# A change to a kernel

A Trainium2 kernel in Tile for eight cores. Each change is traced through the code before it is run; then its result is given, and at the end why.

## The inputs

From the reference program:

~~~python
kernel_name = 'mk_adaln_attn_ffn_d1_seqx_r8_5ad9c4'
~~~

The reference program's inputs, by name, type and shape, before any split over the cores:

~~~text
x: bfloat16 [128, 32, 256]
cond_2048: bfloat16 [128, 256]
L0_cond_rms_weight: bfloat16 [256]
L0_cond_Wk: bfloat16 [256, 256]
L0_cond_Wo: bfloat16 [256, 256]
L0_cond_ln_gamma: bfloat16 [256]
L0_cond_ln_beta: bfloat16 [256]
L0_attn_W_attn: bfloat16 [256, 768]
L0_attn_b_attn: bfloat16 [768]
L0_attn_W_proj: bfloat16 [256, 256]
L0_attn_b_proj: bfloat16 [256]
L0_cond2_W_ih: bfloat16 [256, 768]
L0_cond2_W_hh: bfloat16 [256, 768]
L0_cond2_b_ih: bfloat16 [768]
L0_cond2_b_hh: bfloat16 [768]
L0_ffn_weight: bfloat16 [256, 256]
L0_ffn_scale_weight: bfloat16 [256]
L0_ffn_bias: bfloat16 [256]
~~~

## The kernel

This version passes the check below.

~~~python
import numpy as np
import ml_dtypes
from concourse import bass, mybir
BF = mybir.dt.bfloat16
F32 = mybir.dt.float32
AF = mybir.ActivationFunctionType
OP = mybir.AluOpType
AX = mybir.AxisListType
ROUNDS = [(0, 16), (16, 16)]
CHUNKS = [(0, 8), (8, 8), (16, 8), (24, 4), (28, 1), (29, 2), (31, 1)]
def input_shard_spec():
    return {"x": (("core_a", "core_b", "hbm"), None, None)}
def _pack(d):
    off, arrs, o = {}, [], 0
    for k, a in d.items():
        a = np.asarray(a, dtype=np.float32)
        off[k] = (o, a.shape[1])
        arrs.append(a)
        o += a.shape[1]
    return off, np.concatenate(arrs, axis=1)
def _consts():
    p = np.arange(128)[:, None]
    c = np.arange(512)[None, :]
    c32, c128 = c[:, :32], c[:, :128]
    first = {"BS": (p // 4 == c32), "I128": (p == c128)}
    key, m = p % 32, 2.0 ** (-(8.0 / 32) * 1)
    val = np.where(key <= c32, (key - c32) * m, -30000.0).astype(np.float32)
    hi = val.astype(ml_dtypes.bfloat16).astype(np.float32)
    sel = np.zeros((128, 4))
    sel[0, 0] = sel[0, 2] = sel[1, 2] = sel[0, 3] = 1.0
    sel[1, 1] = sel[1, 3] = 0.5
    second = {
        "TM": (p // 8 == c // 32),
        "I32R": (p % 32 == c128 % 32),
        "I32X": (p % 32 == c // 16),
        "G4": (p // 32 == c128 // 32),
        "ONE32": (p // 32 == c32 // 8),
        "BB": np.where(p < 32, hi, np.where((p < 64) & (key <= c32), val - hi, 0.0)),
        "SEL": sel,
        "FQ": (p // 64 == c32 // 16) & (p % 16 == c32 % 16),
    }
    f = {
        "GM": (p // 8 == c128 // 8),
        "MS": (p % 8 == c[:, :8]),
        "MH": np.where((p // 8) % 4 == c[:, :4], 8.0 ** -0.5, 0.0),
        "MR": (p // 32 == c[:, :4]),
        "MJ": ((p // 16) % 4 == c[:, :4]),
        "EPS": np.full((128, 1), 1e-6),
    }
    (o1, a1), (o2, a2), (o3, a3) = _pack(first), _pack(second), _pack(f)
    return o1, a1.astype(ml_dtypes.bfloat16), o2, a2.astype(ml_dtypes.bfloat16), o3, a3
def kernel(tc, ins, outs):
    nc = tc.nc
    out = outs[0]
    x, cond = ins["x"], ins["cond_2048"]
    o1, a1, o2, a2, o3, a3 = _consts()
    c1_d = nc.inline_tensor(a1, name="c_first")
    c2_d = nc.inline_tensor(a2, name="c_second")
    cf_d = nc.inline_tensor(a3, name="c_f32")
    ET = mybir.EngineType
    with (
        tc.sbuf_pool(name="w", bufs=1) as W,
        tc.sbuf_pool(name="st", bufs=2) as ST,
        tc.psum_pool(name="ps", bufs=1) as PS,
        tc.manual_schedule(engines={ET.PE, ET.Activation, ET.DVE, ET.Pool}),
    ):
        def bank(i, shape=(128, 512), dt=F32):
            return PS.tile(list(shape), dt, tag="b%d" % i, name="b%d" % i)
        def mm(o, l, r, start, stop=True, tp=None):
            nc.tensor.matmul(o, l, r, start=start, stop=stop, skip_group_check=True, tile_position=tp)
        xt = W.tile([128, 4, 256], BF, name="xt")
        c1 = W.tile([128, a1.shape[1]], BF, name="c1")
        c2 = W.tile([128, a2.shape[1]], BF, name="c2")
        cf = W.tile([128, a3.shape[1]], F32, name="cf")
        wk = W.tile([128, 2, 256], BF, name="wk")
        wo = W.tile([128, 2, 256], BF, name="wo")
        watt = W.tile([128, 2, 768], BF, name="watt")
        wproj = W.tile([128, 2, 256], BF, name="wproj")
        wih = W.tile([128, 2, 768], BF, name="wih")
        whh = W.tile([128, 2, 768], BF, name="whh")
        wff = W.tile([128, 2, 256], BF, name="wff")
        wrow = W.tile([2, 128], BF, name="wrow")
        qrow = W.tile([2, 128], BF, name="qrow")
        vrow = W.tile([14, 128], BF, name="vrow")
        brow = W.tile([128, 768], BF, name="brow")
        frow = W.tile([128, 256], BF, name="frow")
        h0r = W.tile([16, 256], BF, name="h0r")
        def wview(n):
            return ins[n].rearrange("(k p) n -> p k n", p=128)
        def rows(n):
            return ins[n].rearrange("(n p) -> n p", p=128)
        def row(n):
            return ins[n].rearrange("(o n) -> o n", o=1)
        zt = W.tile([128, 512], BF, name="zt")
        nc.vector.memset(zt[:], 0.0)
        nc.sync.dma_start(out=xt[:], in_=x.rearrange("(g b) t e -> (b t) g e", g=4))
        nc.scalar.dma_start(out=c1[:], in_=c1_d[:, :])
        nc.sync.dma_start(out=wk[:], in_=wview("L0_cond_Wk"))
        nc.gpsimd.dma_start(out=wrow[:], in_=rows("L0_cond_rms_weight"))
        nc.gpsimd.dma_start(out=qrow[:], in_=cond[1:2, :].rearrange("o (n p) -> (o n) p", p=128))
        nc.sync.dma_start(out=cf[:], in_=cf_d[:, :])
        nc.scalar.preload_act_table_set("natural_log_exp_and_others")
        nc.sync.dma_start(out=wo[:], in_=wview("L0_cond_Wo"))
        nc.sync.dma_start(out=c2[:], in_=c2_d[:, :])
        nc.sync.dma_start(out=watt[:], in_=wview("L0_attn_W_attn"))
        for i, (n, k) in enumerate((("L0_cond_ln_gamma", 2), ("L0_cond_ln_beta", 2), ("L0_attn_b_attn", 6),
                                    ("L0_attn_b_proj", 2), ("L0_ffn_scale_weight", 2))):
            o = (0, 2, 4, 10, 12)[i]
            nc.gpsimd.dma_start(out=vrow[o:o + k, :], in_=rows(n))
        for i in range(4):
            nc.vector.memset(brow[:, i * 192:(i + 1) * 192], 0.0)
        nc.vector.memset(frow[:], 0.0)
        RR = [W.tile([128, 32], F32, name="R%d" % i) for i in range(4)]
        for r in RR:
            nc.vector.memset(r[:], 0.0)
        nc.sync.dma_start(out=wproj[:], in_=wview("L0_attn_W_proj"))
        nc.sync.dma_start(out=wih[:], in_=wview("L0_cond2_W_ih"))
        nc.sync.dma_start(out=whh[:], in_=wview("L0_cond2_W_hh"))
        nc.gpsimd.dma_start(out=wff[:], in_=wview("L0_ffn_weight"))
        nc.sync.dma_start(out=brow[0:1, :], in_=row("L0_cond2_b_ih"))
        nc.sync.dma_start(out=brow[1:2, :], in_=row("L0_cond2_b_hh"))
        nc.sync.dma_start(out=frow[0:1, :], in_=row("L0_ffn_bias"))
        pid = nc.sync.partition_id()
        nc.sync.dma_start(out=h0r[:], in_=cond[bass.ds(pid * 16, 16), :])
        def C(k):
            src, (o, n) = (c1, o1[k]) if k in o1 else (c2, o2[k])
            return src[:, o:o + n]
        def Cf(k):
            o, n = o3[k]
            return cf[:, o:o + n]
        I128 = C("I128")
        wb = bank(3)
        def warm(n, cols=512):
            for _ in range(n):
                mm(wb[:, 0:cols], zt[:, 0:128], zt[:, 0:cols], start=True)
        whq = W.tile([128, 2, 768], BF, name="whq")
        whn = W.tile([128, 2, 768], BF, name="whn")
        wfs = W.tile([128, 2, 256], BF, name="wfs")
        for dst, gate, f in ((whq, 0, 0.25), (whq, 1, 0.5), (whq, 2, 0.125), (whn, 0, -0.5), (whn, 2, -0.25)):
            gs = slice(gate * 256, gate * 256 + 256)
            nc.gpsimd.tensor_scalar(dst[:, :, gs], whh[:, :, gs], f, 1.0, op0=OP.mult, op1=OP.mult)
        warm(99, 32)
        brp = [bank(kk) for kk in range(2)]
        for kk in range(2):
            for g in range(4):
                mm(brp[kk][:, g * 32: g * 32 + 32],
                   xt[:, g, kk * 128:(kk + 1) * 128], C("BS"), start=(g == 0))
        brT = W.tile([128, 2, 128], BF, name="brT")
        nc.vector.tensor_copy(brT[:, 0, :], brp[0][:, 0:128])
        nc.scalar.copy(brT[:, 1, :], brp[1][:, 0:128])
        wkT = W.tile([128, 2, 256], BF, name="wkT")
        woT = W.tile([128, 2, 256], BF, name="woT")
        def transpose_w(src, tags):
            tps = [bank(tag, (128, 1024), BF) for tag in tags]
            for hk in range(2):
                for ok in range(2):
                    nc.tensor.transpose(tps[hk][:, ok * 128: ok * 128 + 128],
                                        src[:, ok, hk * 128:(hk + 1) * 128], I128)
            return tps
        tpw = transpose_w(wk, (7, 6))
        nc.vector.tensor_copy(wkT[:, 0, :], tpw[0][:, 0:256])
        nc.scalar.copy(wkT[:, 1, :], tpw[1][:, 0:256])
        wqr = W.tile([2, 128], BF, name="wqr")
        nc.vector.tensor_mul(wqr[:], wrow[:], qrow[:])
        kp = bank(1)
        for kk in range(2):
            mm(kp[:, 0:256], brT[:, kk, :], wkT[:, kk, :], start=(kk == 0))
        sq = W.tile([128, 256], BF, name="sq")
        ssq = W.tile([128, 1], F32, name="ssq")
        nc.scalar.activation(sq[:], kp[:, 0:256], AF.Square, accum_out=ssq[:])
        wqp = bank(5, (128, 1024), BF)
        nc.tensor.transpose(wqp[:, 0:2], wqr[:], I128[:2, :2])
        wq = W.tile([128, 2], BF, name="wq")
        nc.vector.tensor_copy(wq[:], wqp[:, 0:2])
        vv = bank(5)
        for hk in range(2):
            for ok in range(2):
                mm(vv[:, hk:hk + 1], wk[:, ok, hk * 128:(hk + 1) * 128], wq[:, ok:ok + 1],
                   start=(hk == 0 and ok == 0))
        vvs = W.tile([128, 2], BF, name="vvs")
        nc.vector.tensor_copy(vvs[:], vv[:, 0:2])
        for kk in range(2):
            mm(vv[:, 8:9], brT[:, kk, :], vvs[:, kk:kk + 1], start=False)
        tpo = transpose_w(wo, (4, 0))
        num = W.tile([128, 1], F32, name="num")
        nc.vector.tensor_copy(num[:], vv[:, 8:9])
        lr = W.tile([128, 1], F32, name="lr")
        rr = W.tile([128, 1], F32, name="rr")
        nc.scalar.activation(lr[:], ssq[:], AF.Ln, scale=1.0 / 256, bias=Cf("EPS"))
        nc.scalar.activation(rr[:], lr[:], AF.Exp, scale=-0.5)
        sr = W.tile([128, 8], F32, name="sr")
        nc.vector.tensor_scalar(sr[:], Cf("MS"), rr[:], num[:], op0=OP.mult, op1=OP.mult)
        sc = W.tile([128, 1], F32, name="sc")
        nc.vector.tensor_mul(sc[:], rr[:], num[:])
        nc.scalar.copy(woT[:, 0, :], tpo[0][:, 0:256])
        nc.vector.tensor_copy(woT[:, 1, :], tpo[1][:, 0:256])
        sp = bank(1)
        mm(sp[:, 0:8], Cf("GM"), sr[:], start=True)
        bwp = bank(2)
        for kk in range(2):
            mm(bwp[:, 0:256], brT[:, kk, :], woT[:, kk, :], start=(kk == 0))
        nm = W.tile([128, 1], F32, name="nm")
        nc.vector.tensor_reduce(nm[:], sp[:, 0:8], axis=AX.X, op=OP.max, negate=True)
        ee = W.tile([128, 8], F32, name="ee")
        den = W.tile([128, 1], F32, name="den")
        es = W.tile([128, 1], F32, name="es")
        nc.scalar.activation(ee[:], sp[:, 0:8], AF.Exp, bias=nm[:], accum_out=den[:])
        nc.scalar.activation(es[:], sc[:], AF.Exp, bias=nm[:])
        brWo = W.tile([128, 256], BF, name="brWo")
        nc.vector.tensor_copy(brWo[:], bwp[:, 0:256])
        xp = [bank(4 + g) for g in range(4)]
        for g in range(4):
            mm(xp[g][:, 0:256], I128, xt[:, g, :], start=True)
        rden = W.tile([128, 1], F32, name="rden")
        nc.vector.reciprocal(rden[:], den[:])
        brWoS = W.tile([128, 256], BF, name="brWoS")
        nc.vector.tensor_scalar(brWoS[:], brWo[:], es[:], rden[:], op0=OP.mult, op1=OP.mult)
        TM = C("TM")
        mv = W.tile([128, 4, 2], F32, name="mv")
        bs = W.tile([128, 4, 6], F32, name="bs")
        lv = W.tile([128, 4], F32, name="lv")
        rs = W.tile([128, 4], F32, name="rs")
        nmr = W.tile([128, 4], F32, name="nmr")
        xh = W.tile([128, 4, 256], BF, name="xh")
        for g in range(4):
            mm(xp[g][:, 0:256], TM[:, g * 128:(g + 1) * 128], brWoS[:], start=False)
        vp = bank(2, (128, 1024), BF)
        nc.tensor.transpose(vp[:, 0:14], vrow[:], I128[:14, :14])
        warm(4)
        def rstd(p):
            s = slice(2 * p, 2 * p + 2)
            nc.scalar.activation(lv[:, s], mv[:, s, 1], AF.Ln, bias=Cf("EPS"))
            nc.scalar.activation(rs[:, s], lv[:, s], AF.Exp, scale=-0.5)
        def nmr_dve(g):
            s = slice(g, g + 1)
            nc.vector.scalar_tensor_tensor(nmr[:, s], mv[:, g, 0:1], -1.0, rs[:, s], op0=OP.mult, op1=OP.mult)
        def xh_act(g):
            s = slice(g, g + 1)
            nc.scalar.activation(xh[:, g, :], xp[g][:, 0:256], AF.Identity, bias=nmr[:, s], scale=rs[:, s])
        def xh_dve(g):
            s = slice(g, g + 1)
            nc.vector.tensor_scalar(xh[:, g, :], xp[g][:, 0:256], mv[:, g, 0:1], rs[:, s], op0=OP.subtract, op1=OP.mult)
        tpk = {}
        def xh_tr(g):
            h, o = g // 2, (g % 2) * 128
            for kk in range(2):
                if (h, kk) not in tpk:
                    tpk[h, kk] = bank(2 * h + kk, (128, 1024), BF)
                nc.tensor.transpose(tpk[h, kk][:, o:o + 128], xh[:, g, kk * 128:(kk + 1) * 128], I128)
        x1T = W.tile([128, 2, 512], BF, name="x1T")
        vc = W.tile([128, 14], F32, name="vc")
        gam, bet = vc[:, 0:2], vc[:, 2:4]
        def x1_half(h):
            cs = slice(h * 256, h * 256 + 256)
            nc.scalar.activation(x1T[:, 0, cs], tpk[h, 0][:, 0:256], AF.Identity, bias=bet[:, 0:1], scale=gam[:, 0:1])
            nc.vector.tensor_scalar(x1T[:, 1, cs], tpk[h, 1][:, 0:256], gam[:, 1:2], bet[:, 1:2], op0=OP.mult, op1=OP.add)
        def bst(g):
            nc.vector.bn_stats(bs[:, g, :], xp[g][:, 0:256])
        def bag(g):
            nc.vector.bn_aggr(mv[:, g, :], bs[:, g, :])
        bv = W.tile([128, 2], BF, name="bv")
        bp = W.tile([128, 2], F32, name="bp")
        bst(0)
        bst(1)
        bag(0)
        nc.vector.tensor_copy(vc[:], vp[:, 0:14])
        bag(1)
        rstd(0)
        bst(2)
        bst(3)
        nc.vector.tensor_copy(bv[:], vc[:, 8:10])
        nmr_dve(0)
        bag(2)
        bag(3)
        xh_act(0)
        xh_dve(1)
        misc = bank(2)
        for ok in range(2):
            for ik in range(2):
                mm(misc[:, ok:ok + 1], wproj[:, ik, ok * 128:ok * 128 + 128], bv[:, ik:ik + 1],
                   start=(ok == 0 and ik == 0))
        xh_tr(0)
        xh_tr(1)
        rstd(1)
        nc.vector.tensor_add(bp[:], misc[:, 0:2], vc[:, 10:12])
        nmr_dve(3)
        xh_dve(2)
        xh_act(3)
        x1_half(0)
        xh_tr(2)
        xh_tr(3)
        x1_half(1)
        qT = W.tile([128, 2, 512], BF, name="qT")
        kT = W.tile([128, 2, 512], BF, name="kT")
        kbd = W.tile([128, 2, 16, 4, 32], BF, name="kbd")
        pk0, pq0 = [bank(4), bank(0)], [bank(6), bank(1)]
        pk1, pq1 = bank(5), bank(7)
        def qk_mm(dst, off, h, start):
            cs = slice(h * 256, h * 256 + 256)
            for kk in range(2):
                mm(dst, watt[:, kk, off:off + 128], x1T[:, kk, cs], start=(kk == 0 and start))
        for h in range(2):
            qk_mm(pk0[h][:, 0:256], 256, h, True)
            qk_mm(pq0[h][:, 0:256], 0, h, True)
        for d, o in ((pk1, 384), (pq1, 128)):
            for h in range(2):
                qk_mm(d[:, h * 256:h * 256 + 256], o, h, h == 0)
        h0 = W.tile([128, 2, 16], BF, name="h0")
        h0q = W.tile([128, 2, 16], BF, name="h0q")
        for h in range(2):
            cs = slice(h * 256, h * 256 + 256)
            nc.scalar.activation(kT[:, 0, cs], pk0[h][:, 0:256], AF.Identity, bias=vc[:, 6:7])
            nc.vector.tensor_scalar(qT[:, 0, cs], pq0[h][:, 0:256], vc[:, 4:5], None, op0=OP.add)
        nc.scalar.activation(kT[:, 1, :], pk1[:], AF.Identity, bias=vc[:, 7:8])
        def h0_mm(bk):
            hp = bank(bk, (128, 1024), BF)
            for kk in range(2):
                nc.tensor.transpose(hp[:, kk * 16:kk * 16 + 16], h0r[:, kk * 128:(kk + 1) * 128], I128[:16, :16])
            return hp
        def h0_e(hp):
            v = hp[:, 0:32].rearrange("p (k b) -> p k b", k=2)
            nc.scalar.activation(h0[:], v, AF.Copy, scale=2.0)
            nc.scalar.activation(h0q[:], v, AF.Copy, scale=4.0)
        def kexp(hf, h, eng):
            src = kT[:, hf, :].rearrange("p (b k) -> p b k", k=32)
            if eng == "p":
                nc.gpsimd.tensor_scalar(kbd[:, hf, :, h, :], src, Cf("MH")[:, h:h + 1], 1.0, op0=OP.mult, op1=OP.mult)
            else:
                nc.vector.tensor_scalar(kbd[:, hf, :, h, :], src, Cf("MH")[:, h:h + 1], None, op0=OP.mult)
        qx = [W.tile([128, 32, 4, nq], BF, name="qx%d" % r) for r, (q0, nq) in enumerate(ROUNDS)]
        def qexp(r, hfs=(0, 1), eng="v", js=range(4)):
            q0, nq = ROUNDS[r]
            lo, hi = hfs[0] * 16, hfs[-1] * 16 + 16
            for j in js:
                src = qT[:].rearrange("p f (b q) -> p (f b) q", q=32)[:, lo:hi, q0:q0 + nq]
                if eng == "s":
                    nc.scalar.activation(qx[r][:, lo:hi, j, :], src, AF.Copy, scale=Cf("MR")[:, j:j + 1])
                elif eng == "p":
                    nc.gpsimd.tensor_scalar(qx[r][:, lo:hi, j, :], src, Cf("MR")[:, j:j + 1], 1.0, op0=OP.mult, op1=OP.mult)
                else:
                    nc.vector.tensor_scalar(qx[r][:, lo:hi, j, :], src, Cf("MR")[:, j:j + 1], None, op0=OP.mult)
        for h in range(4):
            kexp(0, h, "v" if h < 3 else "p")
        qexp(0, (0,), "v", (0, 1))
        qexp(0, (0,), "p", (2,))
        qexp(0, (0,), "s", (3,))
        kexp(1, 2, "p")
        kexp(1, 3, "p")
        kexp(1, 0, "v")
        kexp(1, 1, "v")
        vcm = W.tile([128, 1024], BF, name="vcm")
        vbd = W.tile([128, 128, 4, 8], BF, name="vbd")
        def v_proj(g):
            pv = bank(4 + g)
            for bb in range(8):
                b = g * 8 + bb
                for kk in range(2):
                    for r in range(4):
                        wv = watt[:, kk, 512:768].rearrange("p (j h d) -> p j h d", h=4, d=8)[:, :, r, :]
                        mm(pv[32 * r:32 * r + 32, bb * 64:bb * 64 + 64],
                           x1T[:, kk, b * 32:b * 32 + 32], wv, start=(bb == 0 and kk == 0), tp=(0, 32 * r))
            return pv
        def v_evac(g, pv):
            nc.scalar.copy(vcm[:, g * 512:(g + 1) * 512], pv[:])
        def vmask(g, r, eng):
            src = vcm[:, g * 512:(g + 1) * 512].rearrange("p (u d) -> p u d", d=8)
            dst = vbd[:, g * 64:(g + 1) * 64, r, :]
            if eng == "s":
                nc.scalar.activation(dst, src, AF.Copy, scale=Cf("MR")[:, r:r + 1])
            elif eng == "v":
                nc.vector.tensor_scalar(dst, src, Cf("MR")[:, r:r + 1], None, op0=OP.mult)
            else:
                nc.gpsimd.tensor_scalar(dst, src, Cf("MR")[:, r:r + 1], 1.0, op0=OP.mult, op1=OP.mult)
        I32R, I32X = C("I32R"), C("I32X")
        P = [W.tile([128, 32, 4, nq], BF, name="P%d" % r) for r, (q0, nq) in enumerate(ROUNDS)]
        Pf = [p[:].rearrange("p f j q -> p (f j q)") for p in P]
        S, dgs, mxs = {}, {}, {}
        def s_bias(r, i, bk):
            q0, nq = ROUNDS[r]
            S[r, i] = bank(bk)
            mm(S[r, i][:].rearrange("p (f q) -> p f q", q=nq), I32R,
               C("BB")[:, q0:q0 + nq].unsqueeze(1).to_broadcast([128, 512 // nq, nq]), start=True)
        def s_mm(r, i):
            q0, nq = ROUNDS[r]
            n = 4 * nq
            for k in range(512 // n):
                f = i * (512 // n) + k
                mm(S[r, i][:, k * n:(k + 1) * n], kbd[:, f // 16, f % 16, :, :].rearrange("p h k -> p (h k)"),
                   qx[r][:, f, :, :].rearrange("p j q -> p (j q)"), start=False)
        def smax(r, i, part=None):
            if (r, i) not in mxs:
                mxs[r, i] = W.tile([128, 16], BF, name="mx%d%d" % (r, i))
            gs = slice(0, 16) if part is None else slice(part * 8, part * 8 + 8)
            nc.vector.tensor_reduce(mxs[r, i][:, gs], S[r, i][:].rearrange("p (b q) -> p b q", q=32)[:, gs, :],
                                    axis=AX.X, op=OP.max, apply_transpose=True, negate=True)
        def sdg(r, i, eng):
            dg = ST.tile([128, 32, 16], BF, name="dg", bufs=4)
            (nc.gpsimd if eng == "p" else nc.vector).tensor_tensor(
                dg[:], mxs[r, i][:].unsqueeze(1).to_broadcast([128, 32, 16]),
                I32X.rearrange("p (q b) -> p q b", b=16), op=OP.mult)
            dgs[r, i] = dg
        def g4(r, i):
            mm(S[r, i][:].rearrange("p (b q) -> p b q", q=32), C("G4"),
               dgs[r, i][:].rearrange("p q b -> p b q"), start=False)
        def pexp(r, i):
            nc.scalar.activation(Pf[r][:, i * 512:(i + 1) * 512], S[r, i][:], AF.Exp)
        wfT = W.tile([128, 2, 256], BF, name="wfT")
        wfq = W.tile([128, 2, 256], BF, name="wfq")
        wfn = W.tile([128, 2, 256], BF, name="wfn")
        attnT = [W.tile([128, 2, 16 * nq], BF, name="attnT%d" % r) for r, (q0, nq) in enumerate(ROUNDS)]
        xnT = W.tile([128, 2, 512], BF, name="xnT")
        AT, RI, SU_, PR = {}, {}, {}, {}
        def su_mm(r, hf, bk):
            q0, nq = ROUNDS[r]
            SU_[r, hf] = bank(bk)
            for j in range(4):
                mm(SU_[r, hf][32 * j:32 * j + 32, 0:16 * nq].rearrange("p (f q) -> p f q", q=nq), C("ONE32"),
                   P[r][:, hf * 16:hf * 16 + 16, j, :], start=True, tp=(0, 32 * j))
        def at_mm(r, hf, bk, bs_=range(16)):
            q0, nq = ROUNDS[r]
            shared = r == 1 and hf == 1
            if shared:
                AT[r, hf] = AT[r, 0][:, 256:512]
            elif bk is not None:
                AT[r, hf] = bank(bk)
            for b in bs_:
                for j in range(4):
                    u = b * 8 + hf * 4 + j
                    f = hf * 16 + b
                    mm(AT[r, hf][32 * j:32 * j + 32, b * nq:(b + 1) * nq],
                       vbd[:, u, :, :].rearrange("p h d -> p (h d)"),
                       P[r][:, f, j, :], start=(b == 0 and not shared), tp=(0, 32 * j))
        LS = {}
        def rinv_ln(r, hf):
            sl = SU_[r, hf][:, 0:16 * ROUNDS[r][1]]
            nc.scalar.activation(sl, sl, AF.Ln)
        def rinv_exp(r, hf):
            n = 16 * ROUNDS[r][1]
            RI[r, hf] = W.tile([128, n], F32, name="ri%d%d" % (r, hf))
            nc.scalar.activation(RI[r, hf][:], SU_[r, hf][:, 0:n], AF.Exp, scale=-1.0)
        RC, RP = {}, {}
        def sums(r, bk):
            nq = ROUNDS[r][1]
            RP[r] = bank(bk)
            for s in range(nq):
                mm(RP[r][:, s * 4:s * 4 + 4], Pf[r][:, s * 128:(s + 1) * 128],
                   C("G4").rearrange("p (h k) -> p h k", k=32)[:, :, 0], start=(s == 0))
        def recip(r, half):
            n = 4 * ROUNDS[r][1]
            if r not in RC:
                RC[r] = (W.tile([128, n], F32, name="rc%d" % r), W.tile([128, n // 4, 4, 4, 8], BF, name="rcx%d" % r))
            cs, ss = slice(half * n // 2, (half + 1) * n // 2), slice(half * n // 8, (half + 1) * n // 8)
            nc.vector.reciprocal(RC[r][0][:, cs], RP[r][:, cs])
            src = RC[r][0][:, cs].rearrange("p (s h) -> p s h", h=4).unsqueeze(3).to_broadcast([128, n // 8, 4, 8])
            for j in range(4):
                nc.gpsimd.tensor_scalar(RC[r][1][:, ss, j, :, :], src, Cf("MJ")[:, j:j + 1], 1.0, op0=OP.mult, op1=OP.mult)
        def spread(r, half, bk=None):
            nq = ROUNDS[r][1]
            if half == 0:
                RP[r, 0] = bank(bk)
            for s in range(half * nq // 2, (half + 1) * nq // 2):
                mm(RP[r, 0][:, s * 32:s * 32 + 32].rearrange("p (f q) -> p f q", q=nq),
                   RC[r][1][:, s].rearrange("p j h d -> p (j h d)"),
                   C("FQ").rearrange("p (f q) -> p f q", q=nq), start=(s == 0))
        def spread_e(r, hf):
            n = 16 * ROUNDS[r][1]
            RI[r, hf] = W.tile([128, n], F32, name="ri%d%d" % (r, hf))
            nc.scalar.copy(RI[r, hf][:], RP[r, 0][:, hf * n:(hf + 1) * n])
        def norm(r, hf):
            n = 16 * ROUNDS[r][1]
            nc.vector.tensor_tensor(attnT[r][:, hf, :], AT[r, hf][:, 0:n], RI[r, hf][:, 0:n], op=OP.mult)
        def proj_x(r, ok, bk=None):
            q0, nq = ROUNDS[r]
            n = 16 * nq
            PR[r, ok] = bank(bk)[:, 0:n]
            for g in range(4):
                mm(PR[r, ok][:, g * 4 * nq:(g + 1) * 4 * nq].rearrange("p (b t) -> p b t", t=nq),
                   xt[:, g, ok * 128:(ok + 1) * 128],
                   I128.rearrange("p (b t) -> p b t", t=32)[:, :, q0:q0 + nq], start=(g == 0))
        def proj_xx(r, bk):
            q0, nq = ROUNDS[r]
            n = 16 * nq
            tile = bank(bk)
            for ok in range(2):
                PR[r, ok] = tile[:, ok * n:(ok + 1) * n]
                for g in range(4):
                    mm(PR[r, ok][:, g * 4 * nq:(g + 1) * 4 * nq].rearrange("p (b t) -> p b t", t=nq),
                       xt[:, g, ok * 128:(ok + 1) * 128],
                       I128.rearrange("p (b t) -> p b t", t=32)[:, :, q0:q0 + nq], start=(g == 0 and ok == 0))
        def proj_w(r, ok, ik):
            mm(PR[r, ok], wproj[:, ik, ok * 128:(ok + 1) * 128], attnT[r][:, ik, :], start=False)
        def proj_e(r, ok, eng, lo=0, n=None):
            q0, nq = ROUNDS[r]
            n = nq if n is None else n
            dst = xnT[:, ok, (q0 + lo) * 16:(q0 + lo + n) * 16].rearrange("p (t b) -> p t b", b=16)
            src = PR[r, ok].rearrange("p (b t) -> p t b", t=nq)[:, lo:lo + n, :]
            if eng == "s":
                nc.scalar.activation(dst, src, AF.Identity, bias=bp[:, ok:ok + 1])
            else:
                nc.vector.tensor_scalar(dst, src, bp[:, ok:ok + 1], None, op0=OP.add)
        SEL = C("SEL")
        hs = W.tile([128, 2, 512], BF, name="hs")
        gbk = {}
        def ones(i, n):
            return SEL[:, i:i + 1].to_broadcast([128, n]).rearrange("p (s b) -> p s b", b=16)
        def r_bias(m, bk):
            gbk[0, m] = bank(bk)
            mm(gbk[0, m][:].rearrange("p (s b) -> p s b", b=16), brow[:, m * 128:m * 128 + 128], ones(2, 512), start=True)
        def r_x(s0, ns, kks=(0, 1), ms=(0, 1)):
            for m in ms:
                for kk in kks:
                    mm(gbk[0, m][:, s0 * 16:(s0 + ns) * 16], wih[:, kk, m * 128:m * 128 + 128],
                       xnT[:, kk, s0 * 16:(s0 + ns) * 16], start=False)
        def z_view(k, half):
            return gbk[1, k][:].rearrange("p (s m b) -> p s m b", m=2, b=16)[:, half * 8:half * 8 + 8]
        vb = W.tile([128, 6], F32, name="vb")
        def vb_mm(bk):
            tp = bank(bk)
            for m in range(2):
                mm(tp[:, m:m + 1], brow[:, 256 + m * 128:384 + m * 128], SEL[:, 2:3], start=(m == 0))
                mm(tp[:, 2 + 2 * m:4 + 2 * m], brow[:, 512 + m * 128:640 + m * 128], SEL[:, 1:4:2], start=False)
            return tp
        def copy(eng, dst, src):
            if eng == "s":
                nc.scalar.copy(dst, src)
            else:
                nc.vector.tensor_copy(dst, src)
        def z_seed(k, half, eng, bk=None):
            if bk is not None:
                gbk[1, k] = bank(bk)
            copy(eng, z_view(k, half), vb[:, 0:2].unsqueeze(1).unsqueeze(3).to_broadcast([128, 8, 2, 16]))
        def z_bias(k, half, start=False):
            for m in range(2):
                mm(z_view(k, half)[:, :, m, :], brow[:, 256 + m * 128:384 + m * 128], ones(2, 128), start=start and m == 0)
        def pair_seed(k, bk, ns, eng):
            gbk[2, k] = bank(bk)
            copy(eng, pair_view(k)[:, 0:ns],
                 vb[:, 2:6].rearrange("p (m two) -> p m two", two=2).unsqueeze(1).unsqueeze(3).to_broadcast([128, ns, 2, 16, 2]))
        def pair_bias(k, s0):
            n = (8 - s0) * 16
            for m in range(2):
                for two in range(2):
                    mm(pair_view(k)[:, s0:, m, :, two], brow[:, 512 + m * 128:640 + m * 128], ones((1, 3)[two], n), start=False)
        def z_x(t0, kks=(0, 1), n=8):
            v = gbk[1, (t0 // 8) % 2][:].rearrange("p (s m b) -> p s m b", m=2, b=16)
            s0 = (t0 // 16) * 8 + t0 % 8
            for m in range(2):
                for kk in kks:
                    mm(v[:, s0:s0 + n, m, :], wih[:, kk, 256 + m * 128:256 + m * 128 + 128],
                       xnT[:, kk, t0 * 16:(t0 + n) * 16].rearrange("p (s b) -> p s b", b=16), start=False)
        def pair_view(k):
            return gbk[2, k][:].rearrange("p (s m b two) -> p s m b two", m=2, b=16, two=2)
        def pair_x(k, kks=(0, 1), s0=0, n=8):
            for m in range(2):
                for kk in kks:
                    mm(pair_view(k)[:, s0:s0 + n, m, :, 1], wih[:, kk, 512 + m * 128:512 + m * 128 + 128],
                       xnT[:, kk, k * 128 + s0 * 16:k * 128 + (s0 + n) * 16].rearrange("p (s b) -> p s b", b=16),
                       start=False)
        pv0 = v_proj(0)
        nc.scalar.activation(qT[:, 1, :], pq1[:], AF.Identity, bias=vc[:, 5:6])
        for i in range(2):
            s_bias(0, i, i)
            s_mm(0, i)
        s_bias(0, 2, 2)
        pv1 = v_proj(1)
        qexp(0, (1,), "v", (0,))
        qexp(0, (1,), "s", (2, 3))
        smax(0, 0)
        qexp(0, (1,), "v", (1,))
        v_evac(0, pv0)
        v_evac(1, pv1)
        s_mm(0, 2)
        s_bias(0, 3, 3)
        s_mm(0, 3)
        sdg(0, 0, "p")
        smax(0, 1)
        for g in range(2):
            for r in range(4 if g == 0 else 1):
                vmask(g, r, "p")
        vmask(1, 3, "s")
        qexp(1, (1,), "p")
        g4(0, 0)
        pexp(0, 0)
        smax(0, 2)
        sdg(0, 1, "v")
        sdg(0, 2, "v")
        hp = h0_mm(4)
        h0_e(hp)
        vbp = vb_mm(6)
        nc.scalar.copy(vb[:], vbp[:, 0:6])
        g4(0, 1)
        pexp(0, 1)
        g4(0, 2)
        pexp(0, 2)
        smax(0, 3)
        sdg(0, 3, "v")
        r_bias(0, 7)
        s_bias(1, 1, 5)
        proj_x(0, 0, 6)
        g4(0, 3)
        pexp(0, 3)
        su_mm(0, 0, 0)
        rinv_ln(0, 0)
        rinv_exp(0, 0)
        qexp(1, (0,))
        vmask(1, 1, "v")
        vmask(1, 2, "v")
        s_bias(1, 0, 4)
        s_mm(1, 0)
        su_mm(0, 1, 2)
        rinv_ln(0, 1)
        rinv_exp(0, 1)
        nc.scalar.preload_act_table(AF.Tanh)
        at_mm(0, 0, 1)
        at_mm(0, 1, 3)
        smax(1, 0)
        sdg(1, 0, "p")
        r_bias(1, 0)
        norm(0, 0)
        proj_w(0, 0, 0)
        proj_x(0, 1, 1)
        proj_w(0, 1, 0)
        norm(0, 1)
        pair_seed(0, 3, 4, "v")
        proj_w(0, 0, 1)
        proj_w(0, 1, 1)
        s_mm(1, 1)
        gbk[1, 0] = bank(2)
        z_bias(0, 0, True)
        proj_e(0, 0, "v", 0, 4)
        proj_e(0, 1, "v", 0, 4)
        proj_e(0, 1, "s", 4, 12)
        smax(1, 1, 0)
        smax(1, 1, 1)
        sdg(1, 1, "p")
        for ok in range(2):
            nc.gpsimd.tensor_scalar(wfs[:, ok, :], wff[:, ok, :], vc[:, 12 + ok:13 + ok], 0.5, op0=OP.mult, op1=OP.mult)
        every = [W.tile([128, tn, 256], BF, name="every%d" % i) for i, (t0, tn) in enumerate(CHUNKS)]
        fbk = {}
        with tc.collective(replica_groups=[list(range(8))], shared_outs=[e[:] for e in every],
                           sems=len(CHUNKS)) as cc:
            fill = {e: {t: [] for t in range(34)} for e in "pav"}
            def at(e, t, f, *a):
                fill[e][t].append(lambda: f(*a))
            def run(e, t):
                for f in fill[e][t]:
                    f()
            def sch(t, p=(), act=(), v=()):
                for e, fs in (("p", p), ("a", act), ("v", v)):
                    for f, *args in fs:
                        at(e, t, f, *args)
            def keep(bk, n):
                mm(bank(bk)[:, 0:n], zt[:, 0:128], zt[:, 0:n], start=True)
            def keep_s(i, n):
                mm(S[1, i][:, 0:n], zt[:, 0:128], zt[:, 0:n], start=False)
            sch(0, [(s_bias, 1, 2, 1), (s_mm, 1, 2), (pair_bias, 0, 4)], [(proj_e, 0, 0, "s", 4, 12)], [(smax, 1, 2, 0)])
            sch(1, [(s_bias, 1, 3, 6), (s_mm, 1, 3), (z_x, 4, (0, 1), 4)], v=[(smax, 1, 2, 1), (sdg, 1, 2, "p")])
            sch(2, [(g4, 1, 0), (r_x, 4, 4), (pair_x, 0, (0, 1), 4, 4)], [(pexp, 1, 0)], [(smax, 1, 3, 0)])
            sch(3, [(g4, 1, 1), (at_mm, 1, 0, 4, range(7))], [(pexp, 1, 1)], [(smax, 1, 3, 1), (sdg, 1, 3, "p")])
            sch(4, [(at_mm, 1, 0, None, range(7, 9)), (g4, 1, 2), (keep, 5, 256)], [(pexp, 1, 2)])
            sch(5, [(at_mm, 1, 0, None, range(9, 12)), (g4, 1, 3), (keep, 5, 256)], [(pexp, 1, 3)], [(z_seed, 1, 0, "v", 1)])
            sch(6, [(sums, 1, 5), (keep_s, 3, 128), (z_x, 8)], [(pair_seed, 1, 6, 8, "s")], [(recip, 1, 0)])
            sch(7, [(pair_x, 1), (r_x, 8, 8)], v=[(recip, 1, 1)])
            sch(8, [(at_mm, 1, 0, None, range(12, 16)), (at_mm, 1, 1, None, range(8)), (z_bias, 0, 1)])
            sch(9, [(spread, 1, 0, 5), (at_mm, 1, 1, None, range(8, 16))], [(spread_e, 1, 0)], [(norm, 1, 0)])
            sch(10, [(spread, 1, 1), (proj_xx, 1, 3)], [(spread_e, 1, 1)], [(norm, 1, 1)])
            sch(11, [(proj_w, 1, 0, 0), (proj_w, 1, 1, 0)], [(pair_seed, 2, 5, 8, "s")])
            sch(12, [(proj_w, 1, 0, 1), (proj_w, 1, 1, 1)], [(proj_e, 1, 0, "s")])
            sch(13, [(pair_x, 2, (0,)), (z_x, 16, (0,))], [(proj_e, 1, 1, "s")])
            sch(14, [(pair_x, 2, (1,)), (z_x, 16, (1,))])
            sch(15, [(r_x, 16, 8)])
            sch(17, act=[(pair_seed, 3, 6, 8, "s")])
            sch(18, act=[(z_seed, 1, 1, "s")])
            sch(21, [(pair_x, 3)])
            sch(22, [(z_x, 24)])
            sch(23, [(r_x, 24, 8)])
            def wf_tr():
                fbk["w"] = transpose_w(wfs, (4, 3))
            def wf_e(k):
                nc.scalar.copy(wfT[:, k, :], fbk["w"][k][:, 0:256])
                nc.gpsimd.tensor_scalar(wfq[:, k, :], wfT[:, k, :], 0.5, 1.0, op0=OP.mult, op1=OP.mult)
                nc.gpsimd.tensor_scalar(wfn[:, k, :], wfT[:, k, :], -1.0, 1.0, op0=OP.mult, op1=OP.mult)
            at("p", 16, wf_tr)
            at("a", 16, wf_e, 0)
            at("a", 16, wf_e, 1)
            LAST = len(CHUNKS) - 1
            def halves(ci):
                rows_, fp = CHUNKS[ci][1] * 16, fbk[ci]
                if rows_ <= 32:
                    return [(fp[k % len(fp)][32 * k:32 * k + rows_, 0:128], slice(k * 128, k * 128 + 128), (0, 32 * k))
                            for k in range(2)]
                return [(fp[0][:rows_, 0:256], slice(0, 256), None)]
            def steps(ci):
                t0, tn = CHUNKS[ci]
                return slice(t0 * 16, (t0 + tn) * 16)
            def ffn_bias(ci, bks):
                nt = CHUNKS[ci][1] * 16
                fbk[ci] = [bank(bk) for bk in bks]
                for k, (fp, es, tp) in enumerate(halves(ci)):
                    mm(fp, SEL[:, 0:1].to_broadcast([128, nt]), frow[:, es], start=True, tp=tp)
            def ffn_x(ci):
                hv = halves(ci)
                for kk in range(2):
                    fp, _, tp = hv[kk % len(hv)]
                    mm(fp if tp else fp[:, kk * 128:kk * 128 + 128], xnT[:, kk, steps(ci)], I128, start=False, tp=tp)
            def ffn_mm(ci):
                for kk in range(2):
                    for fp, es, tp in halves(ci):
                        mm(fp, hs[:, kk, steps(ci)], wfT[:, kk, es], start=False, tp=tp)
            def ffn_out(ci):
                t0, tn = CHUNKS[ci]
                mine = W.tile([tn * 16, 256], BF, name="mine%d" % ci)
                for k, (fp, es, tp) in enumerate(halves(ci)):
                    copy("v" if ci == LAST and k == 0 else "s", mine[:, es], fp)
                inc = cc.remote_dma_broadcast_einops(every[ci][:], mine[:], remote_sem=cc.sems[ci],
                                                     repeat="R (t b) e -> S (R b) t e", sizes={"b": 16})
                cc.wait_inc(cc.sems[ci], inc, acquire=[every[ci][:]])
                nc.sync.dma_start(out=out[:, t0:t0 + tn, :], in_=every[ci][:])
            sch(17, [(ffn_bias, 0, (4,)), (ffn_x, 0)])
            sch(18, [(ffn_mm, 0)])
            sch(19, [(ffn_bias, 1, (3,)), (ffn_x, 1)], [(ffn_out, 0)])
            sch(20, [(ffn_mm, 1)], [(ffn_out, 1)])
            sch(24, [(ffn_bias, 2, (4,)), (ffn_x, 2)])
            sch(25, [(ffn_mm, 2)], [(ffn_out, 2)])
            sch(26, [(ffn_bias, 3, (3,)), (ffn_x, 3)])
            sch(27, [(ffn_bias, 4, (4,)), (ffn_x, 4)])
            sch(28, [(ffn_mm, 3)], [(ffn_out, 3)])
            sch(29, [(ffn_mm, 4), (ffn_bias, 5, (3,))], [(ffn_out, 4)])
            sch(30, [(ffn_x, 5), (ffn_bias, 6, (2, 5)), (ffn_x, 6)])
            sch(31, [(ffn_mm, 5)], [(ffn_out, 5)])
            hprev, qcur, nu = h0[:], h0q, None
            for t in range(32):
                rb, zb, pb = (gbk[0, 0], gbk[0, 1]), gbk[1, (t // 8) % 2], gbk[2, t // 8]
                zcol = zb[:].rearrange("p (s m b) -> p s m b", m=2, b=16)[:, (t // 16) * 8 + t % 8]
                rcol = [rb[m][:, t * 16:t * 16 + 16] for m in range(2)]
                pcol = pb[:].rearrange("p (s m b two) -> p s m b two", m=2, b=16, two=2)[:, t % 8]
                def rec(g, w, src, kk, m):
                    l = w[:, kk, g * 256 + m * 128:g * 256 + m * 128 + 128]
                    if g == 2:
                        mm(pcol[:, m], l, src[:, kk, :].unsqueeze(2).to_broadcast([128, 16, 2]), start=False)
                    else:
                        mm(rcol[m] if g == 0 else zcol[:, m, :], l, src[:, kk, :], start=False)
                def seq(w, src, items):
                    for g, kk, m in items:
                        rec(g, w, src, kk, m)
                for g, m in ((2, 0), (2, 1), (0, 0), (0, 1)):
                    seq(whq, qcur, [(g, kk, m) for kk in range(2)])
                if t == 0:
                    for kk in range(2):
                        r_x(0, 4, (kk,))
                        pair_x(0, (kk,), 0, 4)
                    z_x(0, (0, 1), 4)
                if nu is not None:
                    for kk in range(2):
                        seq(whn, nu, [(g, kk, m) for g in (0, 2) for m in range(2)])
                for kk in range(2):
                    for m in range(2):
                        rec(1, whq, hprev, kk, m)
                R = RR[2 * (t % 2):2 * (t % 2) + 2]
                for m in range(2):
                    nc.scalar.activation(R[m][:].rearrange("p (b two) -> p b two", two=2)[:, :, 1], rcol[m],
                                         AF.Tanh, scale=0.5)
                Z = ST.tile([128, 2, 16], F32, name="Z")
                nc.scalar.activation(Z[:], zcol, AF.Tanh, scale=0.5)
                so = [rb[m][:, (t - 2) * 16:t * 16] if t > 1 and t not in (2, 7, 15, 23) else ST.tile([128, 32], F32, name="so%d" % m)[:]
                      for m in range(2)]
                N = []
                for m in range(2):
                    pin = pcol[:, m].rearrange("p b two -> p (b two)")
                    nc.vector.tensor_tensor_scan(so[m], R[m][:], pin, 0.0, op0=OP.mult, op1=OP.add)
                    n = ST.tile([128, 16], F32, name="N%d" % m)
                    nc.scalar.activation(n[:], so[m].rearrange("p (b two) -> p b two", two=2)[:, :, 1], AF.Tanh)
                    N.append(n)
                for e in ("ap", "pa")[min(t, 1)]:
                    run(e, t)
                q = ST.tile([128, 2, 16], BF, name="q")
                nuf = ST.tile([128, 2, 16], BF, name="nuf")
                nc.vector.scalar_tensor_tensor(q[:, :, :], Z[:], 1.0, hprev, op0=OP.add, op1=OP.mult)
                for m in range(2):
                    nc.vector.scalar_tensor_tensor(nuf[:, m, :], Z[:, m, :], -1.0, N[m][:], op0=OP.add, op1=OP.mult)
                hnew = hs[:, :, t * 16:(t + 1) * 16]
                if t == 31:
                    for w, src in ((wfq, q), (wfn, nuf)):
                        for kk in range(2):
                            for fp, es, tp in halves(LAST):
                                mm(fp, src[:, kk, :], w[:, kk, es], start=False, tp=tp)
                    break
                for m in range(2):
                    nc.vector.scalar_tensor_tensor(hnew[:, m, :], q[:, m, :], 0.5, nuf[:, m, :], op0=OP.mult, op1=OP.subtract)
                run("v", t)
                qcur, nu, hprev = q, nuf, hnew
            ffn_out(LAST)
~~~

## The check

Each version is built for the chip and then run in the instruction-level simulator with its race detector on. The run must end, and the outputs must be finite and agree with the reference within bounds. A version can fail by a data race, a semaphore race, a deadlock, NaN or inf, wrong values, a read of memory that it has not written, or a refusal by the build. The simulator fills memory that was never written with NaN and refuses most reads of bytes that still belong to an earlier tile. Tile gives a tile its slot at its first write; tiles of one tag take their slots in the order in which the code first writes them, while other ready work may be reordered; a deadlock over slots is found when the kernel is built.

## Change 1, to the kernel above

~~~diff
--- before.py
+++ after.py
@@ -350,9 +350,12 @@
         kexp(1, 1, "v")
         vcm = W.tile([128, 1024], BF, name="vcm")
         vbd = W.tile([128, 128, 4, 8], BF, name="vbd")
-        def v_proj(g):
-            pv = bank(4 + g)
-            for bb in range(8):
+        pvs = {}
+        def v_proj(g, bbs=range(8)):
+            if g not in pvs:
+                pvs[g] = bank(4 + g)
+            pv = pvs[g]
+            for bb in bbs:
                 b = g * 8 + bb
                 for kk in range(2):
                     for r in range(4):
@@ -477,16 +480,28 @@
                 mm(PR[r, ok][:, g * 4 * nq:(g + 1) * 4 * nq].rearrange("p (b t) -> p b t", t=nq),
                    xt[:, g, ok * 128:(ok + 1) * 128],
                    I128.rearrange("p (b t) -> p b t", t=32)[:, :, q0:q0 + nq], start=(g == 0))
-        def proj_xx(r, bk):
+        def proj_xx(r, bk, oks=(0, 1)):
             q0, nq = ROUNDS[r]
             n = 16 * nq
-            tile = bank(bk)
-            for ok in range(2):
-                PR[r, ok] = tile[:, ok * n:(ok + 1) * n]
+            if 0 in oks:
+                PR[r] = bank(bk)
+            for ok in oks:
+                PR[r, ok] = PR[r][:, ok * n:(ok + 1) * n]
                 for g in range(4):
                     mm(PR[r, ok][:, g * 4 * nq:(g + 1) * 4 * nq].rearrange("p (b t) -> p b t", t=nq),
                        xt[:, g, ok * 128:(ok + 1) * 128],
                        I128.rearrange("p (b t) -> p b t", t=32)[:, :, q0:q0 + nq], start=(g == 0 and ok == 0))
+        cut = [W.tile([128, 16, 4], BF, name="cut0"), W.tile([128, 16, 12], BF, name="cut1")]
+        def norm_cut(i):
+            nq = ROUNDS[0][1]
+            ts = (slice(0, 4), slice(4, 16))[i]
+            nc.vector.tensor_tensor(cut[i][:], AT[0, 1][:, 0:16 * nq].rearrange("p (b t) -> p b t", t=nq)[:, :, ts],
+                                    RI[0, 1][:].rearrange("p (b t) -> p b t", t=nq)[:, :, ts], op=OP.mult)
+        def proj_cut(i, ok):
+            nq = ROUNDS[0][1]
+            ts = (slice(0, 4), slice(4, 16))[i]
+            mm(PR[0, ok].rearrange("p (b t) -> p b t", t=nq)[:, :, ts], wproj[:, 1, ok * 128:(ok + 1) * 128],
+               cut[i][:], start=False)
         def proj_w(r, ok, ik):
             mm(PR[r, ok], wproj[:, ik, ok * 128:(ok + 1) * 128], attnT[r][:, ik, :], start=False)
         def proj_e(r, ok, eng, lo=0, n=None):
@@ -529,18 +544,23 @@
             if bk is not None:
                 gbk[1, k] = bank(bk)
             copy(eng, z_view(k, half), vb[:, 0:2].unsqueeze(1).unsqueeze(3).to_broadcast([128, 8, 2, 16]))
-        def z_bias(k, half, start=False):
+        def z_bias(k, half, s0=0, s1=8, bk=None):
+            if bk is not None:
+                gbk[1, k] = bank(bk)
             for m in range(2):
-                mm(z_view(k, half)[:, :, m, :], brow[:, 256 + m * 128:384 + m * 128], ones(2, 128), start=start and m == 0)
+                mm(z_view(k, half)[:, s0:s1, m, :], brow[:, 256 + m * 128:384 + m * 128], ones(2, 16 * (s1 - s0)),
+                   start=bk is not None and m == 0)
         def pair_seed(k, bk, ns, eng):
             gbk[2, k] = bank(bk)
             copy(eng, pair_view(k)[:, 0:ns],
                  vb[:, 2:6].rearrange("p (m two) -> p m two", two=2).unsqueeze(1).unsqueeze(3).to_broadcast([128, ns, 2, 16, 2]))
-        def pair_bias(k, s0):
-            n = (8 - s0) * 16
+        def pair_bias(k, s0, s1=8, bk=None):
+            if bk is not None:
+                gbk[2, k] = bank(bk)
             for m in range(2):
                 for two in range(2):
-                    mm(pair_view(k)[:, s0:, m, :, two], brow[:, 512 + m * 128:640 + m * 128], ones((1, 3)[two], n), start=False)
+                    mm(pair_view(k)[:, s0:s1, m, :, two], brow[:, 512 + m * 128:640 + m * 128],
+                       ones((1, 3)[two], 16 * (s1 - s0)), start=bk is not None and m == 0 and two == 0)
         def z_x(t0, kks=(0, 1), n=8):
             v = gbk[1, (t0 // 8) % 2][:].rearrange("p (s m b) -> p s m b", m=2, b=16)
             s0 = (t0 // 16) * 8 + t0 % 8
@@ -558,11 +578,13 @@
                        start=False)
         pv0 = v_proj(0)
         nc.scalar.activation(qT[:, 1, :], pq1[:], AF.Identity, bias=vc[:, 5:6])
-        for i in range(2):
-            s_bias(0, i, i)
-            s_mm(0, i)
+        s_bias(0, 0, 0)
+        v_proj(1, range(3))
+        s_mm(0, 0)
+        s_bias(0, 1, 1)
+        s_mm(0, 1)
         s_bias(0, 2, 2)
-        pv1 = v_proj(1)
+        pv1 = v_proj(1, range(3, 8))
         qexp(0, (1,), "v", (0,))
         qexp(0, (1,), "s", (2, 3))
         smax(0, 0)
@@ -596,10 +618,11 @@
         sdg(0, 3, "v")
         r_bias(0, 7)
         s_bias(1, 1, 5)
-        proj_x(0, 0, 6)
+        proj_xx(0, 6, (0,))
         g4(0, 3)
         pexp(0, 3)
         su_mm(0, 0, 0)
+        proj_xx(0, 6, (1,))
         rinv_ln(0, 0)
         rinv_exp(0, 0)
         qexp(1, (0,))
@@ -618,18 +641,16 @@
         r_bias(1, 0)
         norm(0, 0)
         proj_w(0, 0, 0)
-        proj_x(0, 1, 1)
         proj_w(0, 1, 0)
-        norm(0, 1)
-        pair_seed(0, 3, 4, "v")
-        proj_w(0, 0, 1)
-        proj_w(0, 1, 1)
+        norm_cut(0)
+        norm_cut(1)
+        proj_cut(0, 0)
+        proj_cut(0, 1)
+        pair_bias(0, 0, 4, 1)
+        z_bias(0, 0, 0, 4, 2)
         s_mm(1, 1)
-        gbk[1, 0] = bank(2)
-        z_bias(0, 0, True)
         proj_e(0, 0, "v", 0, 4)
         proj_e(0, 1, "v", 0, 4)
-        proj_e(0, 1, "s", 4, 12)
         smax(1, 1, 0)
         smax(1, 1, 1)
         sdg(1, 1, "p")
@@ -653,17 +674,17 @@
                 mm(bank(bk)[:, 0:n], zt[:, 0:128], zt[:, 0:n], start=True)
             def keep_s(i, n):
                 mm(S[1, i][:, 0:n], zt[:, 0:128], zt[:, 0:n], start=False)
-            sch(0, [(s_bias, 1, 2, 1), (s_mm, 1, 2), (pair_bias, 0, 4)], [(proj_e, 0, 0, "s", 4, 12)], [(smax, 1, 2, 0)])
-            sch(1, [(s_bias, 1, 3, 6), (s_mm, 1, 3), (z_x, 4, (0, 1), 4)], v=[(smax, 1, 2, 1), (sdg, 1, 2, "p")])
-            sch(2, [(g4, 1, 0), (r_x, 4, 4), (pair_x, 0, (0, 1), 4, 4)], [(pexp, 1, 0)], [(smax, 1, 3, 0)])
-            sch(3, [(g4, 1, 1), (at_mm, 1, 0, 4, range(7))], [(pexp, 1, 1)], [(smax, 1, 3, 1), (sdg, 1, 3, "p")])
+            sch(0, [(proj_cut, 1, 0), (proj_cut, 1, 1), (s_bias, 1, 2, 3), (s_mm, 1, 2)], [(proj_e, 0, 0, "s", 4, 12)], [(smax, 1, 2, 0)])
+            sch(1, [(s_bias, 1, 3, 6), (s_mm, 1, 3), (pair_bias, 0, 4)], [(proj_e, 0, 1, "s", 4, 12)], v=[(smax, 1, 2, 1), (sdg, 1, 2, "p")])
+            sch(2, [(z_bias, 0, 0, 4, 8), (g4, 1, 0), (z_x, 4, (0, 1), 4), (r_x, 4, 4)], [(pexp, 1, 0)], [(smax, 1, 3, 0)])
+            sch(3, [(g4, 1, 1), (pair_x, 0, (0, 1), 4, 4), (at_mm, 1, 0, 4, range(7))], [(pexp, 1, 1)], [(smax, 1, 3, 1), (sdg, 1, 3, "p")])
             sch(4, [(at_mm, 1, 0, None, range(7, 9)), (g4, 1, 2), (keep, 5, 256)], [(pexp, 1, 2)])
-            sch(5, [(at_mm, 1, 0, None, range(9, 12)), (g4, 1, 3), (keep, 5, 256)], [(pexp, 1, 3)], [(z_seed, 1, 0, "v", 1)])
+            sch(5, [(at_mm, 1, 0, None, range(9, 12)), (g4, 1, 3), (keep, 5, 256)], [(pexp, 1, 3)], [(z_seed, 1, 0, "v", 3)])
             sch(6, [(sums, 1, 5), (keep_s, 3, 128), (z_x, 8)], [(pair_seed, 1, 6, 8, "s")], [(recip, 1, 0)])
             sch(7, [(pair_x, 1), (r_x, 8, 8)], v=[(recip, 1, 1)])
             sch(8, [(at_mm, 1, 0, None, range(12, 16)), (at_mm, 1, 1, None, range(8)), (z_bias, 0, 1)])
             sch(9, [(spread, 1, 0, 5), (at_mm, 1, 1, None, range(8, 16))], [(spread_e, 1, 0)], [(norm, 1, 0)])
-            sch(10, [(spread, 1, 1), (proj_xx, 1, 3)], [(spread_e, 1, 1)], [(norm, 1, 1)])
+            sch(10, [(spread, 1, 1), (proj_xx, 1, 1)], [(spread_e, 1, 1)], [(norm, 1, 1)])
             sch(11, [(proj_w, 1, 0, 0), (proj_w, 1, 1, 0)], [(pair_seed, 2, 5, 8, "s")])
             sch(12, [(proj_w, 1, 0, 1), (proj_w, 1, 1, 1)], [(proj_e, 1, 0, "s")])
             sch(13, [(pair_x, 2, (0,)), (z_x, 16, (0,))], [(proj_e, 1, 1, "s")])
@@ -718,14 +739,14 @@
                 nc.sync.dma_start(out=out[:, t0:t0 + tn, :], in_=every[ci][:])
             sch(17, [(ffn_bias, 0, (4,)), (ffn_x, 0)])
             sch(18, [(ffn_mm, 0)])
-            sch(19, [(ffn_bias, 1, (3,)), (ffn_x, 1)], [(ffn_out, 0)])
+            sch(19, [(ffn_bias, 1, (1,)), (ffn_x, 1)], [(ffn_out, 0)])
             sch(20, [(ffn_mm, 1)], [(ffn_out, 1)])
             sch(24, [(ffn_bias, 2, (4,)), (ffn_x, 2)])
             sch(25, [(ffn_mm, 2)], [(ffn_out, 2)])
-            sch(26, [(ffn_bias, 3, (3,)), (ffn_x, 3)])
+            sch(26, [(ffn_bias, 3, (1,)), (ffn_x, 3)])
             sch(27, [(ffn_bias, 4, (4,)), (ffn_x, 4)])
             sch(28, [(ffn_mm, 3)], [(ffn_out, 3)])
-            sch(29, [(ffn_mm, 4), (ffn_bias, 5, (3,))], [(ffn_out, 4)])
+            sch(29, [(ffn_mm, 4), (ffn_bias, 5, (1,))], [(ffn_out, 4)])
             sch(30, [(ffn_x, 5), (ffn_bias, 6, (2, 5)), (ffn_x, 6)])
             sch(31, [(ffn_mm, 5)], [(ffn_out, 5)])
             hprev, qcur, nu = h0[:], h0q, None
@@ -746,9 +767,8 @@
                 for g, m in ((2, 0), (2, 1), (0, 0), (0, 1)):
                     seq(whq, qcur, [(g, kk, m) for kk in range(2)])
                 if t == 0:
-                    for kk in range(2):
-                        r_x(0, 4, (kk,))
-                        pair_x(0, (kk,), 0, 4)
+                    r_x(0, 4)
+                    pair_x(0, (0, 1), 0, 4)
                     z_x(0, (0, 1), 4)
                 if nu is not None:
                     for kk in range(2):
@@ -771,7 +791,7 @@
                     n = ST.tile([128, 16], F32, name="N%d" % m)
                     nc.scalar.activation(n[:], so[m].rearrange("p (b two) -> p b two", two=2)[:, :, 1], AF.Tanh)
                     N.append(n)
-                for e in ("ap", "pa")[min(t, 1)]:
+                for e in "pa":
                     run(e, t)
                 q = ST.tile([128, 2, 16], BF, name="q")
                 nuf = ST.tile([128, 2, 16], BF, name="nuf")
~~~

### Trace

1. The diff, in order.
- `v_proj(g, bbs)`: the tile is cached in `pvs`; tags b4 and b5.
- `proj_xx(r, bk, oks)`: may be called per `ok`; the tile is kept in `PR[r]`.
- New `cut`, `norm_cut`, `proj_cut`: two BF tiles of 64 and 192 columns. They replace `norm(0, 1)` and `proj_w(0, ok, 1)`.
- `z_bias` and `pair_bias`: gain step ranges and an optional bank with a start flag.
- Prologue: `v_proj(1)` is split around `s_mm(0, 0)`.
- Round 0 projection: both halves share b6 (before: b6 and b1).
- Pair 0 moves from b3 to b1 and is seeded by matmul. `gbk[1, 0]` stays in b2. One `proj_e` moves to t=1.
- Schedule: S[1,2] moves b1 to b3; `z_seed(1, 0)` moves b1 to b3; `proj_xx(1)` moves b3 to b1. `z_x`, `pair_x` and the bias calls shift in time.
- FFN chunks 1, 3 and 5 move b3 to b1.
- The t=0 matmul order changes, and fill runs "pa" on every step.

2. `v_proj` split. `v_proj(1, range(3))` first writes b5 with bb=0, kk=0, `start=True`, once per r. Each r covers its own 32-partition quadrant. The second call has bb=3..7, all `start=False`. Do those columns get overwritten first? The start cleared the whole bank's bits in each quadrant, and columns 192:512 are not written until kk=0 of their own bb, so kk=0 overwrites and kk=1 adds. The earlier b5 tile `pk1` is read by the `kT[:, 1, :]` activation above. Closed.

3. `proj_xx(0, 6, (0,))` then `(1,)`. n is 256, so `PR[0, 0]` is columns 0:256 and `PR[0, 1]` is 256:512 of one tile. The only start is g=0, ok=0. With ok=1 the bits of 256:512 are clear, so its writes overwrite, as the Trainium skill's PSUM page describes for a matmul without first_mm. The previous b6 tile `vbp` is read by `nc.scalar.copy(vb[:], vbp[:, 0:6])` before. The keys `0` and `(0, 0)` do not collide. Closed.

4. `norm_cut`. `AT[0, 1]` and `RI[0, 1]` are 256 columns viewed as b=16, t=16. The slices 0:4 and 4:16 match `cut[0]` [128,16,4] and `cut[1]` [128,16,12]. VectorE takes one PSUM input here (AT) and one from SBUF (RI), which the PSUM page allows. `proj_cut` writes the matching strided columns of `PR[0, ok]`: 64 or 192 moving columns. Is attnT[0][:, 1] still read anywhere? `proj_w(0, *, 1)` is gone, so it is not. Steps 4..15 get `proj_cut(1, ok)` at t=0, before `proj_e(0, 0, "s", 4, 12)` under "pa" and before `proj_e(0, 1, "s", 4, 12)` at t=1. That is why "ap" at t=0 was dropped. Closed.

5. `pair_bias(0, 0, 4, 1)`. Tag b1 last held `AT[0, 0]`, read by `norm(0, 0)` earlier. The start matmul is m=0, two=0; the three others land on interleaved columns whose bits are clear, and overwrite. `pair_bias(0, 4)` at t=1 writes steps 4..7, also clear. `pair_x(0, (0,1), 4, 4)` at t=3 follows it, and step t=4 reads them later. The prefix is consumed from t=0 on, after `pair_x(0, (0, 1), 0, 4)`. Closed.

6. `z_bias(0, 0, 0, 4, 2)`. b2 last held `SU_[0, 1]`, read by `rinv_exp(0, 1)`. Steps 4..7 get `z_bias(0, 0, 4, 8)` at t=2, ahead of `z_x(4, (0, 1), 4)` in the same list. The second half is `z_bias(0, 1)` at t=8; arguments k=0, half=1, so s0=0, s1=8, no bank. Values are right.

7. b6 at t=1. `(s_bias, 1, 3, 6)` opens a new b6 tile in the "p" list, before the "a" list's `proj_e(0, 1, "s", 4, 12)` reads the old one. Is that a cycle? The PE waits for ScalarE's `proj_e`. ScalarE's earlier work at t=1 is the tanh set, fed by recurrence matmuls issued on PE before `run("p", 1)`, and by DVE scans. `proj_e(0, 1)` itself needs `proj_cut(1, 1)` of t=0. Nothing there waits on PE work after `s_bias`. The xnT readers for steps 4.. come at t=2 and t=3. It is a stall, not a cycle.

8. b3 chain, early part. `AT[0, 1]` is read by both `norm_cut` calls. Then S[1,2] opens b3 at t=0 with a full 512-column start matmul, and its last reader is `pexp(1, 2)` at t=4. `z_seed(1, 0, "v", 3)` opens `gbk[1, 1]` at t=5. All bits are set by S[1,2], so `z_x(8)` adds onto the DVE seed. Fine so far.

9. How long does `gbk[1, 1]` live in b3? `zb` is `gbk[1, (t // 8) % 2]`: t=8..15 gives k=1, t=16..23 gives k=0, t=24..31 gives k=1 again. Column `(t // 16) * 8 + t % 8` is 8 at t=24 and 15 at t=31. The second half is seeded by `(z_seed, 1, 1, "s")` at t=18 with `bk` None, so it is the same tile. Then `(z_x, 24)` at t=22 writes it and `nc.scalar.activation(Z[:], zcol, ...)` reads it until t=31. b3 is therefore occupied from t=5 to t=31.

10. Does anything else open b3 in that span? The FFN chunks were moved to `(1,)`, and `proj_xx(1, 1)` left b3. One line between hunks is untouched: `fbk["w"] = transpose_w(wfs, (4, 3))`, placed by `at("p", 16, wf_tr)`. `transpose_w` calls `bank(3, (128, 1024), BF)`, and its hk=1 transposes write it first at t=16. The pool has `bufs=1`, so tag b3 has one slot.

11. Following that wait. The hk=1 transpose on PE needs the slot of `gbk[1, 1]`, which is released only after every accessor. These include PE matmuls `z_x(24)` at t=22 and `rec(1, whq, ...)` at t=24..31. PE is among the engines of `tc.manual_schedule`, so it keeps code order, and those matmuls stand behind the transpose. The transpose waits for work queued behind it on the same engine. Unlike step 7, no other engine can free the slot: even `z_seed(1, 1, "s")` at t=18 would not end the tile's life. In the code before the change, b3 had been released by then: `proj_xx(1, 3)` was last read by `proj_e(1, 1)` at t=13, and `z_seed` sat in b1. The cycle is new.

12. The remaining banks. b1: pair 0 is last read at t=7, `proj_xx(1, 1)` opens at t=10 and is last read at t=13, chunk 1 opens at t=19 and is copied by `ffn_out(1)` at t=20, chunk 3 opens at t=26 and is read at t=28, chunk 5 opens at t=29 and is read at t=31. These are disjoint. b2 holds `gbk[1, 0]` to t=23, and `ffn_bias(6, (2, 5))` comes at t=30. b5 holds pair 2 to t=23. No other conflict.

13. Weighing. Arithmetic, start flags and shapes of the new pieces close. One fault stands: `transpose_w(wfs, (4, 3))` at t=16 asks for the single b3 slot while `gbk[1, 1]` needs it until t=31, with the later users behind it on the in-order PE stream. It holds on every schedule and should surface as a slot deadlock when the kernel is built. The forecast is a deadlock.

Verdict before the run: it deadlocks (chance of passing: 4 in 100).

### Result

The version deadlocked.

~~~text
concourse.bass_interp.DeadlockException: Deadlock detected!
Tile b3_1856 (needed by I-1859, InstMatmult from kernel.py::157) is waiting for a slot of tag 'b3' (without tag= or offset=, a tile's tag is its name) of pool 'ps' (bufs=1); all of that tag's slots are held by b3_1271.
If the tiles on a line above must be live at the same time, raise bufs= for their tag or give some of them another tag.
Core 0, ins I-1860, InstMatmult from kernel.py::157 deadlocked waiting for instruction I-1859, InstMatmult from kernel.py::157 to start in instruction I-1860
Core 0, ins I-1864, InstTensorCopy from kernel.py::701 deadlocked waiting for instruction I-1859, InstMatmult from kernel.py::157 to complete in instruction I-1864
Core 0, ins I-1864, InstTensorCopy from kernel.py::701 deadlocked waiting for instruction I-1860, InstMatmult from kernel.py::157 to complete in instruction I-1864
Core 0, ins I-1865, InstTensorScalarPtr from kernel.py::702 deadlocked waiting for instruction I-1864, InstTensorCopy from kernel.py::701 to complete in instruction I-1865
Core 0, ins I-1866, InstTensorScalarPtr from kernel.py::703 deadlocked waiting for instruction I-1864, InstTensorCopy from kernel.py::701 to complete in instruction I-1866
Core 0, ins I-1866, InstTensorScalarPtr from kernel.py::703 deadlocked waiting for instruction I-1865, InstTensorScalarPtr from kernel.py::702 to start in instruction I-1866
Core 0, ins I-1874, InstMatmult from kernel.py::70 deadlocked waiting for instruction I-1860, InstMatmult from kernel.py::157 to start in instruction I-1874
Core 0, ins I-1875, InstMatmult from kernel.py::70 deadlocked waiting for instruction I-1874, InstMatmult from kernel.py::70 to start in instruction I-1875
Core 0, ins I-1876, InstMatmult from kernel.py::70 deadlocked waiting for instruction I-1875, InstMatmult from kernel.py::70 to start in instruction I-1876
Core 0, ins I-1877, InstMatmult from kernel.py::70 deadlocked waiting for ins
~~~

## Trying a fix

Step 11 names this fault. I-1859 and I-1860, line 157, match the two hk=1 transposes; `b3_1271` is likely `gbk[1, 1]`. A repair needs another bank at t=16. Tag b1 is free after `proj_e` at t=13 until `ffn_bias(1, (1,))` at t=19, completing the swap.

~~~diff
--- before.py
+++ after.py
@@ -697,5 +697,5 @@
             sch(23, [(r_x, 24, 8)])
             def wf_tr():
-                fbk["w"] = transpose_w(wfs, (4, 3))
+                fbk["w"] = transpose_w(wfs, (4, 1))
             def wf_e(k):
                 nc.scalar.copy(wfT[:, k, :], fbk["w"][k][:, 0:256])
~~~

The b1 tile lives only within t=16: two transposes write it and `wf_e(1)` copies it out. Tag b3 then keeps `gbk[1, 1]`, its seed and its set bits to the end. The b6 handover at t=1 was already passed by the in-order PE stream. Eight bank timelines recount without overlap; what remains is a value or race fault in the new split projection that the build failure hid. Chance of passing: 90 in 100.

The patched version passed the check.

The run confirms that moving the hk=1 transposes to b1 cures the deadlock, with every part of the change kept and no order added beyond that tag's own slot hand-overs. The forecast's "Eight bank timelines recount without overlap" is too broad: on b6, `s_bias(1, 3, 6)` stands in code before the old tile's last read by `proj_e`, and PE waits. The run does not prove each hunk alone, and the patched version was not run on a chip.

## Why change 1 failed

With `bufs=1`, a PSUM tag holds one live tile, and the next tile takes the slot at its first write, after every use of the old one. When some of those uses stand later on the same in-order engine than that first write, the build cannot order them. The rule comes from the check's text, the pool's code and the message. Before the change the long-lived z tile sat in b1, and b3 was free at t=16.

On a chip. The build stops while the instructions are being ordered, so no program exists and nothing reaches a chip.

The trace in hindsight. Steps 9 to 11 decided it, and they hold: the span t=5 to 31, the request at t=16 and the PE order. Step 12's list of b1 uses holds too, and it shows the gap from t=13 to t=19 that the repair needs. The patched version passes the simulator with the moves of steps 2 to 8 in place, including the bank 6 stall of step 7.

To carry over. When a change swaps the banks of long-lived PSUM tiles under `bufs=1` tags, list every request for each swapped tag, including those in helpers outside the diff such as `transpose_w`. Compare each first write with the last use of the tile now living there. A use that comes later in code is a deadlock only where it waits, directly or through other engines, for work behind that first write; otherwise it is a stall, as on b6.
